# A change to a kernel

A Trainium2 kernel in raw Bass. Each change is traced through the code before it is run; then its result is given, and at the end why.

## The inputs

The reference program's inputs, by name, type and shape:

~~~text
dense_ctx: float32 [2048, 16]
ids: int32 [2048, 32]
tbl_0: float32 [12500, 64]
tbl_1: float32 [1000, 64]
tbl_2: float32 [12500, 64]
tbl_3: float32 [1250, 64]
tbl_4: float32 [1250, 64]
tbl_5: float32 [12500, 64]
tbl_6: float32 [12500, 64]
tbl_7: float32 [12500, 64]
tbl_8: float32 [1250, 64]
tbl_9: float32 [1000, 64]
tbl_10: float32 [12500, 64]
tbl_11: float32 [12500, 64]
tbl_12: float32 [1000, 64]
tbl_13: float32 [1250, 64]
tbl_14: float32 [125000, 64]
tbl_15: float32 [12500, 64]
tbl_16: float32 [12500, 64]
tbl_17: float32 [1250, 64]
tbl_18: float32 [12500, 64]
tbl_19: float32 [1250, 64]
tbl_20: float32 [1000, 64]
tbl_21: float32 [125000, 64]
tbl_22: float32 [1000, 64]
tbl_23: float32 [12500, 64]
tbl_24: float32 [1250, 64]
tbl_25: float32 [1000, 64]
tbl_26: float32 [12500, 64]
tbl_27: float32 [1000, 64]
tbl_28: float32 [1250, 64]
tbl_29: float32 [12500, 64]
tbl_30: float32 [12500, 64]
tbl_31: float32 [12500, 64]
W_top1: float32 [272, 512]
b_top1: float32 [512]
W_top2: float32 [512, 256]
b_top2: float32 [256]
W_top3: float32 [256, 1]
L0_rec_kernel: float32 [64, 496, 64]
L0_rec_W: float32 [256, 496]
L0_rec_b: float32 [256]
~~~

## The kernel

This version passes the check below. Lines that stand in the diff are not repeated here, as marked.

~~~python
from contextlib import ExitStack
import concourse.bass as bass
from concourse import mybir
NUM_FIELDS = 32
EMB = 64
BATCH = 2048
NUM_PAIRS = NUM_FIELDS * (NUM_FIELDS - 1) // 2
DENSE = 16
D1 = 256
H1 = 512
H2 = 256
# ... lines 12 to 39 stand in the diff
    def pair(r, c):
        return r * NUM_FIELDS - r * (r + 1) // 2 + c - r - 1
    slots = [0] * (2 * NBLOCKS)
    for n, (c, j) in enumerate(BLOCKS):
        at = (n // 64) * P + (n % 4) * 32 + 2 * ((n // 4) % 16)
        slots[at] = pair(2 * j, c)
        slots[at + 1] = slots[at] if single(c, j) else pair(2 * j + 1, c)
    return slots
def block_pairs():
    def pair(r, c):
        return r * NUM_FIELDS - r * (r + 1) // 2 + c - r - 1
    out = []
# ... lines 52 to 57 stand in the diff
    i32 = mybir.dt.int32
    u32 = mybir.dt.uint32
    ALU = mybir.AluOpType
    ACT = mybir.ActivationFunctionType
    split_kernel = nc.dram_tensor("split_kernel", (PIECES, P, PIECE), fp32, kind="Internal").ap()
    with ExitStack() as ctx:
        def sb(name, shape, dt=fp32):
            return ctx.enter_context(nc.sbuf_tensor(name, shape, dt))
        def psum(name, shape):
            return ctx.enter_context(nc.psum_tensor(name, shape, fp32))
        def sem(name):
# ... lines 69 to 79 stand in the diff
        ident = sb("ident", [P, P])
        pair_sel = sb("pair_sel", [P, 62])
        w_slots_sb = sb("w_slots_sb", [P, NGROUPS, D1])
        w1_sb = sb("w1_sb", [P, 2, H1])
        w1_dense_sb = sb("w1_dense_sb", [DENSE, H1])
        w2_sb = sb("w2_sb", [P, H1 // P, H2])
        w3_sb = sb("w3_sb", [P, H2 // P])
        l0_b_sb = sb("l0_b_sb", [P, D1 // P])
# ... lines 88 to 191 stand in the diff
                (w2_sb[:], w_top2.rearrange("(g p) n -> p g n", p=P)),
                (w3_sb[:], w_top3),
# ... lines 194 to 257 stand in the diff
            nc.vector.memset(pair_sel[:], 0.0).then_inc(s_consts, 1)
# ... lines 259 to 365 stand in the diff
    from concourse.bass_utils import run_bass_kernel_spmd
    nc = bacc.Bacc("TRN2", target_bir_lowering=False, num_devices=1)
    arrays = {}
    def give(name, a):
        a = np.ascontiguousarray(a)
        arrays[name] = a
        return nc.dram_tensor(name, a.shape, mybir.dt.from_np(a.dtype), kind="ExternalInput").ap()
    def columns(v):
        return np.asarray(v).reshape(-1, P).T
    tables = [give(f"table_{f}", inputs[f"tbl_{f}"]) for f in range(NUM_FIELDS)]
    ids = give("ids", inputs["ids"])
    dense_t = give("dense_t", np.asarray(inputs["dense_ctx"]).T)
    k = np.asarray(inputs["L0_rec_kernel"])
    kernel_blocks = give("kernel_blocks", k[:, block_pairs(), :].reshape(EMB, NBLOCKS * P))
    w_slots = give("w_slots", np.asarray(inputs["L0_rec_W"]).T[slot_pairs()])
    l0_b = give("l0_b", columns(inputs["L0_rec_b"]))
    w_top1 = give("w_top1", inputs["W_top1"])
    b_top1 = give("b_top1", columns(inputs["b_top1"]))
    w_top2 = give("w_top2", inputs["W_top2"])
    b_top2 = give("b_top2", columns(inputs["b_top2"]))
    w_top3 = give("w_top3", columns(inputs["W_top3"]))
    out = nc.dram_tensor("out", (1, BATCH), mybir.dt.float32, kind="ExternalOutput").ap()
    build(nc, tables, ids, dense_t, kernel_blocks, w_slots, l0_b, w_top1, b_top1, w_top2, b_top2, w_top3, out)
    r = run_bass_kernel_spmd(nc, [arrays], core_ids=[0])
    return np.asarray(r.results[0]["out"]).reshape(BATCH, 1)
~~~

## The check

Each version is built for the chip and then run in the instruction-level simulator with its race detector on. The run must end, and the outputs must be finite and agree with the reference within bounds. A version can fail by a data race, a semaphore race, a deadlock, NaN or inf, wrong values, a read of memory that it has not written, or a refusal by the build. The simulator fills memory that was never written with NaN and refuses most reads of bytes that still belong to an earlier tile. The race detector takes semaphore waits and drains, with what follows from them, as order. Queue order serves between TensorE's matmuls and transposes, except in the row-tile case below; on another engine it does not order a compute instruction's write after an earlier compute instruction's read, whatever the distance. It also counts as data races, when nothing orders them, two engines on one PSUM bank and 32-partition quadrant, reads included; two matmuls from different row tiles of one tiling mode into one bank and quadrant; and two Pool instructions in which different Q7 cores both read or both write the same 16 partitions, the cores being counted from each operand's start partition. A wait on an engine's compute instruction covers its earlier compute instructions. Most reads of SBUF or PSUM bytes last written under another tensor's name are refused, padding included.

## Change 1, to the kernel above

~~~diff
--- before.py
+++ after.py
@@ -12,28 +12,30 @@
 P = 128
 CHUNK = 512
 NCHUNKS = BATCH // CHUNK
-NPAIRS = NUM_FIELDS // 2
 TILES = CHUNK // P
+NDOUBLES = NUM_FIELDS // 2
 BLOCKS = [(c, j) for c in range(1, NUM_FIELDS) for j in range((c + 1) // 2)]
 NBLOCKS = len(BLOCKS)
-NDUOS = NBLOCKS // 2
 NQUADS = NBLOCKS // 4
-NGROUPS = NBLOCKS // 64
-QUADS_PER_GROUP = NQUADS // NGROUPS
+GROUP = 64
+NGROUPS = NBLOCKS // GROUP
+GROUP_QUADS = GROUP // 4
 FIRST_BLOCK = {c: next(n for n, b in enumerate(BLOCKS) if b[0] == c) for c in range(1, NUM_FIELDS)}
 LAST_BLOCK = {c: max(n for n, b in enumerate(BLOCKS) if b[0] == c) for c in range(1, NUM_FIELDS)}
 PIECE = 1024
-PIECES = NBLOCKS * P // PIECE
-DUOS_PER_PIECE = PIECE // P // 2
-K_SLOTS = 8
-RAW_SLOTS = 2
-M_SLOTS = 6
+PIECE_BLOCKS = PIECE // P
+PIECES = NBLOCKS // PIECE_BLOCKS
+K_SLOTS = 4
+RAW_SLOTS = 3
+M_SLOTS = 8
 X_SLOTS = 3
+T_BANKS = 4
+TP_BANKS = 2
+SUM_BANKS = 2
 LEAD = 4
-T_DUOS = 2
-TP_BANKS = 2
-RED_BANKS = 2
-MLP_OUTS = 9
+LAYER_TERMS = [NGROUPS] * 2 + [3] * 4 + [4] * 2 + [2]
+NOUTS = len(LAYER_TERMS)
+Z_OUTS, H1_OUTS, H2_OUTS = 2, 6, 8
 def single(c, j):
     return 2 * j + 1 == c
 def slot_pairs():
@@ -52,6 +54,65 @@
     for c, j in BLOCKS:
         out += [pair(2 * j, c), pair(2 * j if single(c, j) else 2 * j + 1, c)]
     return out
+def prod_slot(n):
+    return n // 4 % X_SLOTS
+LAYER_PHASES = [(0, 1, 2), (3, 4, 5, 6), (7, 8)]
+def layer_phase(k):
+    return next(g for g, outs in enumerate(LAYER_PHASES) if k in outs)
+def layer_bank(k):
+    return (layer_phase(k) + 1) % SUM_BANKS
+def turn_steps():
+    tail = FIRST_BLOCK[NUM_FIELDS - 1]
+    early = {tail + 1: [("transpose", 0)], tail + 3: [("split", 0)], tail + 5: [("transpose", 1)],
+             tail + 7: [("split", 1)], tail + 9: [("transpose", 2)], tail + 11: [("split", 2)]}
+    ahead = {0: [("transpose", 3), ("split", 3)]}
+    for j in range(4, NDOUBLES):
+        n = FIRST_BLOCK[2 * j - LEAD]
+        ahead.setdefault(n, []).append(("transpose", j))
+        ahead.setdefault(n + 2, []).append(("split", j))
+    terms = {}
+    for g, outs in enumerate(LAYER_PHASES):
+        quad = g * GROUP_QUADS + 2
+        for k in outs:
+            for term in range(LAYER_TERMS[k]):
+                terms[quad] = (k, term)
+                quad += 1
+    steps = []
+    for back, blocks in ((1, range(tail, NBLOCKS)), (0, range(tail))):
+        for n in blocks:
+            for kind, j in (early if back else ahead).get(n, []):
+                steps.append((kind, 0, j))
+            steps.append(("block", back, n))
+            if n % 4 == 3:
+                quad = n // 4
+                steps.append(("sum", back, quad - 1) if quad else ("sum", 1, NQUADS - 1))
+                if not back and quad in terms:
+                    steps.append(("layer", 1, terms[quad]))
+    return steps
+def first_turn_steps():
+    steps = [("piece", 0, p) for p in range(K_SLOTS - 1)]
+    p = K_SLOTS - 1
+    for kind, back, n in turn_steps():
+        if back:
+            continue
+        if kind == "block" and p < PIECES and n == (p - K_SLOTS + 1) * PIECE_BLOCKS + 2:
+            steps.append(("piece", 0, p))
+            p += 1
+        steps.append((kind, back, n))
+    while p < PIECES:
+        steps.append(("piece", 0, p))
+        p += 1
+    return steps
+def last_turn_steps():
+    return [step for step in turn_steps() if step[1]]
+def run_turns(engine, turn):
+    turn(0, first_turn_steps())
+    with engine.Fori(1, NCHUNKS) as i:
+        turn(i, turn_steps())
+    turn(NCHUNKS, last_turn_steps())
+def wait(engine, semaphore, count):
+    if not (isinstance(count, int) and count <= 0):
+        engine.wait_ge(semaphore, count)
 def build(nc, tables, ids, dense_t, kernel_blocks, w_slots, l0_b, w_top1, b_top1, w_top2, b_top2, w_top3, out):
     fp32 = mybir.dt.float32
     fp32r = mybir.dt.float32r
@@ -69,11 +130,10 @@
             return ctx.enter_context(nc.semaphore(name))
         k_ring = sb("k_ring", [P, K_SLOTS, PIECE], fp32r)
         k_raw = sb("k_raw", [EMB, RAW_SLOTS, PIECE])
-        k_split = sb("k_split", [P, RAW_SLOTS, PIECE], fp32r)
-        emb = sb("emb", [P, NPAIRS, TILES, 2, EMB])
-        emb_t = sb("emb_t", [P, NUM_FIELDS // 2, CHUNK])
+        emb = sb("emb", [P, NDOUBLES, TILES, 2, EMB])
+        emb_t = sb("emb_t", [P, NDOUBLES, CHUNK])
+        parts = sb("parts", [P, TP_BANKS, 2, CHUNK], fp32r)
         mov = sb("mov", [P, M_SLOTS, 2, CHUNK], fp32r)
-        parts = sb("parts", [P, TP_BANKS, 2, CHUNK], fp32r)
         prod = sb("prod", [P, X_SLOTS, 4, CHUNK])
         ids_sb = sb("ids_sb", [P, BATCH // P, NUM_FIELDS], i32)
         ids_now = sb("ids_now", [P, TILES, NUM_FIELDS], i32)
@@ -88,104 +148,91 @@
         b1_sb = sb("b1_sb", [P, H1 // P])
         b2_sb = sb("b2_sb", [P, H2 // P])
         dense_sb = sb("dense_sb", [DENSE, CHUNK])
-        act_a = sb("act_a", [P, 4, CHUNK])
-        act_b = sb("act_b", [P, 2, CHUNK])
-        y_sb = sb("y_sb", [1, CHUNK])
-        bilinear = psum("bilinear", [P, 2 * T_DUOS, CHUNK])
+        sums_sb = sb("sums_sb", [P, NGROUPS, CHUNK])
+        h1_sb = sb("h1_sb", [P, H1 // P, CHUNK])
+        zh2_sb = sb("zh2_sb", [P, 2, CHUNK])
+        y_sb = sb("y_sb", [1, BATCH])
+        bilinear = psum("bilinear", [P, T_BANKS, CHUNK])
         transposed = psum("transposed", [P, TP_BANKS, CHUNK])
-        pair_sums = psum("pair_sums", [P, RED_BANKS, CHUNK])
+        sums = psum("sums", [P, SUM_BANKS, CHUNK])
         s_ids = sem("s_ids")
         s_weights = sem("s_weights")
         s_consts = sem("s_consts")
-        s_consts_pool = sem("s_consts_pool")
+        s_ident = sem("s_ident")
         s_ids_now = sem("s_ids_now")
         s_raw = [sem(f"s_raw{n}") for n in range(RAW_SLOTS)]
         s_k_hi = sem("s_k_hi")
         s_k_lo = sem("s_k_lo")
-        s_k_stored = [sem(f"s_k_stored{n}") for n in range(RAW_SLOTS)]
+        s_k_stored = [sem(f"s_k_stored{n}") for n in range(K_SLOTS)]
         s_k_loaded = [sem(f"s_k_loaded{n}") for n in range(K_SLOTS)]
         s_gathered = [sem(f"s_gathered{f}") for f in range(NUM_FIELDS)]
         s_emb_open = sem("s_emb_open")
         s_transposed = sem("s_transposed")
+        s_emb_t = sem("s_emb_t")
         s_hi = sem("s_hi")
         s_lo = sem("s_lo")
         s_mov = sem("s_mov")
-        s_emb_t = sem("s_emb_t")
         s_bilinear = sem("s_bilinear")
         s_prod = sem("s_prod")
         s_summed = sem("s_summed")
         s_sums_out = sem("s_sums_out")
         s_dense = sem("s_dense")
-        s_mlp = sem("s_mlp")
-        s_mlp_act = sem("s_mlp_act")
+        s_layer = sem("s_layer")
+        s_layer_out = sem("s_layer_out")
         s_stored = sem("s_stored")
-        CREDITS = [
-            (s_transposed, NPAIRS),
-            (s_bilinear, DUOS_PER_PIECE * K_SLOTS),
-            (s_prod, T_DUOS),
-            (s_summed, X_SLOTS),
-            (s_sums_out, RED_BANKS),
-            (s_lo, TP_BANKS),
-            (s_emb_t, TP_BANKS),
-        ]
-        transposed0, bilinear0, prod0, summed0, sums_out0 = (n for _, n in CREDITS[:5])
-        lo0, emb_t0 = TP_BANKS, TP_BANKS
-        def prepared_before(duo):
-            pairs = []
-            for j in range(NPAIRS):
-                at = 0 if 2 * j <= LEAD else FIRST_BLOCK[2 * j - LEAD] // 2
-                if at == duo:
-                    pairs.append(j)
-            return pairs
+        NMOV = NUM_FIELDS - 1
         block = ctx.enter_context(nc.Block())
         @block.sync
         def _(sp):
             sp.dma_start(ids_sb[:], ids.rearrange("(t p) f -> p t f", p=P)).then_inc(s_ids, 16)
-            for p in range(PIECES):
-                if p >= RAW_SLOTS:
-                    sp.wait_ge(s_k_lo, p - RAW_SLOTS + 1)
-                sp.dma_start(k_raw[:, p % RAW_SLOTS, :],
-                             kernel_blocks[:, p * PIECE:(p + 1) * PIECE]).then_inc(s_raw[p % RAW_SLOTS], 16)
-                if p >= 1:
-                    sp.wait_ge(s_k_lo, p)
-                    sp.dma_start(split_kernel[p - 1], k_split[:, (p - 1) % RAW_SLOTS, :].bitcast(fp32)).then_inc(
-                        s_k_stored[(p - 1) % RAW_SLOTS], 16)
-            sp.wait_ge(s_k_lo, PIECES)
-            sp.dma_start(split_kernel[PIECES - 1], k_split[:, (PIECES - 1) % RAW_SLOTS, :].bitcast(fp32)).then_inc(
-                s_k_stored[(PIECES - 1) % RAW_SLOTS], 16)
-            with sp.Fori(0, NCHUNKS) as i:
-                sp.wait_ge(s_mlp, i * MLP_OUTS)
+            for p in range(PIECES + RAW_SLOTS):
+                if p < PIECES:
+                    wait(sp, s_k_lo, p - RAW_SLOTS + 1)
+                    sp.dma_start(k_raw[:, p % RAW_SLOTS, :],
+                                 kernel_blocks[:, p * PIECE:(p + 1) * PIECE]).then_inc(s_raw[p % RAW_SLOTS], 16)
+                q = p - RAW_SLOTS
+                if q >= 0:
+                    sp.wait_ge(s_k_lo, q + 1)
+                    sp.dma_start(split_kernel[q], k_ring[:, q % K_SLOTS, :].bitcast(fp32)).then_inc(
+                        s_k_stored[q % K_SLOTS], 16)
+            sp.dma_start(dense_sb[:], dense_t[:, 0:CHUNK]).then_inc(s_dense, 16)
+            with sp.Fori(1, NCHUNKS) as i:
+                for p in range(PIECES):
+                    sp.wait_ge(s_bilinear, i * NBLOCKS + PIECE_BLOCKS * (p - K_SLOTS + 1))
+                    sp.wait_ge(s_k_stored[p % K_SLOTS], 16 * (PIECES // K_SLOTS))
+                    sp.dma_start(k_ring[:, p % K_SLOTS, :].bitcast(fp32), split_kernel[p]).then_inc(
+                        s_k_loaded[p % K_SLOTS], 16)
+                sp.wait_ge(s_layer, (i - 1) * NOUTS + H1_OUTS)
                 sp.dma_start(dense_sb[:], dense_t[:, bass.ds(i * CHUNK, CHUNK)]).then_inc(s_dense, 16)
-                for p in range(PIECES):
-                    sp.wait_ge(s_bilinear, i * NDUOS + DUOS_PER_PIECE * (p + 1))
-                    sp.wait_ge(s_k_stored[p % RAW_SLOTS], 16 * (p // RAW_SLOTS + 1))
-                    sp.dma_start(k_ring[:, p % K_SLOTS, :].bitcast(fp32), split_kernel[p]).then_inc(s_k_loaded[p % K_SLOTS], 16)
-                sp.wait_ge(s_mlp_act, i * MLP_OUTS + MLP_OUTS)
-                sp.dma_start(out[:, bass.ds(i * CHUNK, CHUNK)], y_sb[:]).then_inc(s_stored, 16)
-            sp.wait_ge(s_stored, 16 * NCHUNKS)
+            sp.wait_ge(s_layer_out, NCHUNKS * NOUTS)
+            sp.dma_start(out, y_sb[:]).then_inc(s_stored, 16)
+            sp.wait_ge(s_stored, 16)
         @block.gpsimd
         def _(pool):
             pool.wait_ge(s_consts, 1)
             nc.gpsimd.affine_select(out=ident[:], in_=ident[:], compare_op=ALU.not_equal, fill=1.0,
-                                    base=0, pattern=[[-1, P]], channel_multiplier=1).then_inc(s_consts_pool, 1)
+                                    base=0, pattern=[[-1, P]], channel_multiplier=1).then_inc(s_ident, 1)
             pool.wait_ge(s_ids, 16)
-            with pool.Fori(0, NCHUNKS) as i:
+            def gather_chunk(i):
                 for f in range(NUM_FIELDS):
-                    pool.wait_ge(s_gathered[f], i * (16 * TILES))
+                    wait(pool, s_gathered[f], i * (16 * TILES))
                 nc.gpsimd.tensor_copy(ids_now[:], ids_sb[:, bass.ds(i * TILES, TILES), :]).then_inc(s_ids_now, 1)
                 pool.wait_ge(s_ids_now, i + 1)
                 for f in range(NUM_FIELDS):
                     if f % 2 == 0:
-                        pool.wait_ge(s_transposed, i * NPAIRS + f // 2 + 1)
+                        wait(pool, s_transposed, (i - 1) * NDOUBLES + f // 2 + 1)
                         pool.sem_inc(s_emb_open, 1)
                     for t in range(TILES):
                         nc.gpsimd.indirect_dma_start(
                             emb[:, f // 2, t, f % 2, :], None, tables[f],
                             bass.IndirectOffsetOnAxis(ap=ids_now[:, t, f:f + 1].bitcast(u32), axis=0),
                         ).then_inc(s_gathered[f], 16)
+            gather_chunk(0)
+            with pool.Fori(1, NCHUNKS) as i:
+                gather_chunk(i)
         @block.scalar
         def _(act):
-            for dst, src in (
+            weights = (
                 (w_slots_sb[:], w_slots.rearrange("(g p) n -> p g n", p=P)),
                 (w1_sb[:], w_top1[0:D1, :].rearrange("(g p) n -> p g n", p=P)),
                 (w1_dense_sb[:], w_top1[D1:D1 + DENSE, :]),
@@ -194,64 +241,77 @@
                 (l0_b_sb[:], l0_b),
                 (b1_sb[:], b_top1),
                 (b2_sb[:], b_top2),
-            ):
+            )
+            for dst, src in weights:
                 act.dma_start(dst, src).then_inc(s_weights, 16)
-            for p in range(PIECES):
-                q = p % RAW_SLOTS
-                act.wait_ge(s_raw[q], 16 * (p // RAW_SLOTS + 1))
-                if p >= RAW_SLOTS:
-                    act.wait_ge(s_k_stored[q], 16 * (p // RAW_SLOTS))
-                nc.scalar.activation(k_split[0:EMB, q, :], k_raw[:, q, :], ACT.Copy).then_inc(s_k_hi, 1)
-            act.wait_ge(s_weights, 16 * 8)
-            with act.Fori(0, NCHUNKS) as i:
-                def prepare(j):
-                    act.wait_ge(s_transposed, i * NPAIRS + transposed0 + j + 1)
-                    if j == 0:
-                        act.wait_ge(s_prod, i * NDUOS + prod0)
-                    bank = j % TP_BANKS
-                    nc.scalar.activation(emb_t[:, j, :], transposed[:, bank, :], ACT.Copy).then_inc(s_emb_t, 1)
-                    if j >= TP_BANKS:
-                        act.wait_ge(s_mov, i * NUM_FIELDS + 2 * (j - TP_BANKS + 1))
+            act.wait_ge(s_weights, 16 * len(weights))
+            def split_piece(p):
+                slot = p % K_SLOTS
+                act.wait_ge(s_raw[p % RAW_SLOTS], 16 * (p // RAW_SLOTS + 1))
+                wait(act, s_bilinear, PIECE_BLOCKS * (p - K_SLOTS + 1))
+                wait(act, s_k_stored[slot], 16 * (p // K_SLOTS))
+                nc.scalar.activation(k_ring[0:EMB, slot, :], k_raw[:, p % RAW_SLOTS, :],
+                                     ACT.Copy).then_inc(s_k_hi, 1)
+            def transposed_out(i, j):
+                bank = j % TP_BANKS
+                act.wait_ge(s_transposed, i * NDOUBLES + j + 1)
+                wait(act, s_mov, i * NMOV + 2 * (j - TP_BANKS) + 1)
+                nc.scalar.activation(parts[:, bank, 0, :], transposed[:, bank, :], ACT.Copy).then_inc(s_hi, 1)
+                wait(act, s_prod, (i - 1) * NBLOCKS + FIRST_BLOCK[NUM_FIELDS - 1] + j + 1)
+                nc.scalar.activation(emb_t[:, j, :], transposed[:, bank, :], ACT.Copy).then_inc(s_emb_t, 1)
+            def spread(i, j):
+                bank = j % TP_BANKS
+                act.wait_ge(s_hi, i * NDOUBLES + j + 1)
+                act.wait_ge(s_lo, i * NDOUBLES + j + 1)
+                for f in (2 * j, 2 * j + 1):
+                    if f == 0:
+                        continue
+                    if f > M_SLOTS:
+                        act.wait_ge(s_bilinear, i * NBLOCKS + LAST_BLOCK[f - M_SLOTS] + 1)
                     else:
-                        act.wait_ge(s_mov, i * NUM_FIELDS)
-                    nc.scalar.activation(parts[:, bank, 0, :], transposed[:, bank, :], ACT.Copy).then_inc(s_hi, 1)
-                    act.wait_ge(s_hi, i * NPAIRS + j + 1)
-                    act.wait_ge(s_lo, i * NPAIRS + lo0 + j + 1)
-                    for f in (2 * j, 2 * j + 1):
-                        if f > M_SLOTS:
-                            last = LAST_BLOCK[f - M_SLOTS] // 2
-                            act.wait_ge(s_bilinear, i * NDUOS + bilinear0 + last + 1)
-                        half = slice((f % 2) * EMB, (f % 2 + 1) * EMB)
-                        for to in (slice(0, EMB), slice(EMB, P)):
-                            ins = nc.scalar.activation(mov[to, f % M_SLOTS, :, :],
-                                                       parts[half, bank, :, :].bitcast(fp32), ACT.Copy)
-                        ins.then_inc(s_mov, 1)
-                for duo in range(NDUOS):
-                    for j in prepared_before(duo):
-                        prepare(j)
-                    if (duo + 1) % (2 * QUADS_PER_GROUP) == 0:
-                        g = duo // (2 * QUADS_PER_GROUP)
-                        if g == 0:
-                            act.wait_ge(s_mlp, i * MLP_OUTS)
-                        act.wait_ge(s_summed, i * NQUADS + summed0 + QUADS_PER_GROUP * (g + 1))
-                        nc.scalar.activation(act_a[:, g, :], pair_sums[:, g % RED_BANKS, :],
-                                             ACT.Copy).then_inc(s_sums_out, 1)
-                def finish(k, dst, bias, func):
-                    act.wait_ge(s_mlp, i * MLP_OUTS + k + 1)
-                    rows = dst.shape[0]
-                    if bias is None:
-                        act.wait_ge(s_stored, i * 16)
-                        ins = nc.scalar.activation(dst, bilinear[0:rows, k % 4, :], func)
-                    else:
-                        ins = nc.scalar.activation(dst, bilinear[0:rows, k % 4, :], func, bias=bias)
-                    ins.then_inc(s_mlp_act, 1)
-                for m in range(2):
-                    finish(m, act_b[:, m, :], l0_b_sb[:, m:m + 1], ACT.Identity)
-                for m in range(4):
-                    finish(2 + m, act_a[:, m, :], b1_sb[:, m:m + 1], ACT.Relu)
-                for m in range(2):
-                    finish(6 + m, act_b[:, m, :], b2_sb[:, m:m + 1], ACT.Relu)
-                finish(8, y_sb[:], None, ACT.Copy)
+                        old = f - M_SLOTS + NUM_FIELDS
+                        wait(act, s_bilinear, (i - 1) * NBLOCKS + LAST_BLOCK.get(old, -1) + 1)
+                    half = slice((f % 2) * EMB, (f % 2 + 1) * EMB)
+                    nc.scalar.activation(mov[0:EMB, f % M_SLOTS, :, :], parts[half, bank, :, :].bitcast(fp32),
+                                         ACT.Copy)
+                    nc.scalar.activation(mov[EMB:P, f % M_SLOTS, :, :], parts[half, bank, :, :].bitcast(fp32),
+                                         ACT.Copy).then_inc(s_mov, 1)
+            def group_out(i, g):
+                act.wait_ge(s_summed, i * NQUADS + GROUP_QUADS * (g + 1))
+                if g == 0:
+                    wait(act, s_layer, (i - 1) * NOUTS + Z_OUTS)
+                nc.scalar.activation(sums_sb[:, g, :], sums[:, g % SUM_BANKS, :], ACT.Copy).then_inc(s_sums_out, 1)
+            def layer_out(i, k):
+                act.wait_ge(s_layer, i * NOUTS + k + 1)
+                source = sums[:, layer_bank(k), :]
+                if k < Z_OUTS:
+                    nc.scalar.activation(zh2_sb[:, k, :], source, ACT.Identity,
+                                         bias=l0_b_sb[:, k:k + 1]).then_inc(s_layer_out, 1)
+                elif k < H1_OUTS:
+                    m = k - Z_OUTS
+                    nc.scalar.activation(h1_sb[:, m, :], source, ACT.Relu,
+                                         bias=b1_sb[:, m:m + 1]).then_inc(s_layer_out, 1)
+                elif k < H2_OUTS:
+                    m = k - H1_OUTS
+                    nc.scalar.activation(zh2_sb[:, m, :], source, ACT.Relu,
+                                         bias=b2_sb[:, m:m + 1]).then_inc(s_layer_out, 1)
+                else:
+                    nc.scalar.activation(y_sb[:, bass.ds(i * CHUNK, CHUNK)], source[0:1, :],
+                                         ACT.Copy).then_inc(s_layer_out, 1)
+            def turn(now, steps):
+                for kind, back, n in steps:
+                    i = now - back
+                    if kind == "piece":
+                        split_piece(n)
+                    elif kind == "transpose":
+                        transposed_out(i, n)
+                    elif kind == "split":
+                        spread(i, n)
+                    elif kind == "sum" and (n + 1) % GROUP_QUADS == 0:
+                        group_out(i, n // GROUP_QUADS)
+                    elif kind == "layer" and n[1] == LAYER_TERMS[n[0]] - 1:
+                        layer_out(i, n[0])
+            run_turns(act, turn)
         @block.vector
         def _(dve):
             nc.vector.memset(ident[:], 0.0).then_inc(s_consts, 1)
@@ -259,107 +319,116 @@
             dve.wait_ge(s_consts, 2)
             nc.vector.memset(pair_sel[0:EMB, 30:31], 1.0).then_inc(s_consts, 1)
             nc.vector.memset(pair_sel[EMB:P, 31:32], 1.0).then_inc(s_consts, 1)
-            for s, n in CREDITS:
-                dve.sem_inc(s, n)
-            for p in range(PIECES):
-                q = p % RAW_SLOTS
+            def split_piece(p):
+                slot = p % K_SLOTS
                 dve.wait_ge(s_k_hi, p + 1)
-                nc.vector.tensor_tensor(k_split[EMB:P, q, :], k_raw[:, q, :], k_split[0:EMB, q, :].bitcast(fp32),
-                                        ALU.subtract).then_inc(s_k_lo, 1)
-            with dve.Fori(0, NCHUNKS) as i:
-                def prepare(j):
-                    bank = j % TP_BANKS
-                    dve.wait_ge(s_hi, i * NPAIRS + j + 1)
-                    nc.vector.tensor_tensor(parts[:, bank, 1, :], transposed[:, bank, :],
-                                            parts[:, bank, 0, :].bitcast(fp32), ALU.subtract).then_inc(s_lo, 1)
-                for duo in range(NDUOS):
-                    for j in prepared_before(duo):
-                        prepare(j)
-                    (_, j0), (c1, j1) = BLOCKS[2 * duo:2 * duo + 2]
-                    if duo == 0 or BLOCKS[2 * duo - 1][0] != c1:
-                        dve.wait_ge(s_emb_t, i * NPAIRS + emb_t0 + c1 // 2 + 1)
-                    if duo % 2 == 0:
-                        dve.wait_ge(s_summed, i * NQUADS + duo // 2 + 1)
-                    dve.wait_ge(s_bilinear, i * NDUOS + bilinear0 + duo + 1)
-                    other = emb_t[:, j0, :]
-                    both = bass.AP(tensor=other.tensor, offset=other.offset,
-                                   ap=[list(other.ap[0]), [(j1 - j0) * CHUNK, 2], [1, CHUNK]])
-                    at = (duo // 2) % X_SLOTS
-                    b = 2 * (duo % 2)
-                    nc.vector.tensor_tensor(prod[:, at, b:b + 2, :], bilinear[:, b:b + 2, :], both,
-                                            ALU.mult).then_inc(s_prod, 1)
+                nc.vector.tensor_tensor(k_ring[EMB:P, slot, :], k_raw[:, p % RAW_SLOTS, :],
+                                        k_ring[0:EMB, slot, :].bitcast(fp32), ALU.subtract).then_inc(s_k_lo, 1)
+            def split_double(i, j):
+                bank = j % TP_BANKS
+                dve.wait_ge(s_hi, i * NDOUBLES + j + 1)
+                nc.vector.tensor_tensor(parts[:, bank, 1, :], transposed[:, bank, :],
+                                        parts[:, bank, 0, :].bitcast(fp32), ALU.subtract).then_inc(s_lo, 1)
+            def multiply(i, n):
+                c, j = BLOCKS[n]
+                if n == FIRST_BLOCK[c]:
+                    dve.wait_ge(s_emb_t, i * NDOUBLES + c // 2 + 1)
+                if n % 4 == 0:
+                    wait(dve, s_summed, i * NQUADS + n // 4 - X_SLOTS + 1)
+                dve.wait_ge(s_bilinear, i * NBLOCKS + n + 1)
+                nc.vector.tensor_tensor(prod[:, prod_slot(n), n % 4, :], bilinear[:, n % T_BANKS, :],
+                                        emb_t[:, j, :], ALU.mult).then_inc(s_prod, 1)
+            def turn(now, steps):
+                for kind, back, n in steps:
+                    i = now - back
+                    if kind == "piece":
+                        split_piece(n)
+                    elif kind == "split":
+                        split_double(i, n)
+                    elif kind == "block":
+                        multiply(i, n)
+            run_turns(dve, turn)
         @block.tensor
         def _(pe):
             pe.wait_ge(s_consts, 4)
-            pe.wait_ge(s_consts_pool, 1)
+            pe.wait_ge(s_ident, 1)
             pe.wait_ge(s_weights, 16 * 8)
-            with pe.Fori(0, NCHUNKS) as i:
-                def prepare(j):
-                    pe.wait_ge(s_gathered[2 * j], (i + 1) * (16 * TILES))
-                    pe.wait_ge(s_gathered[2 * j + 1], (i + 1) * (16 * TILES))
-                    pe.wait_ge(s_emb_t, i * NPAIRS + j + 1)
-                    pe.wait_ge(s_lo, i * NPAIRS + j + 1)
-                    for t in range(TILES):
-                        last = nc.tensor.transpose(transposed[:, j % TP_BANKS, t * P:(t + 1) * P],
-                                                   emb[:, j, t, :, :], ident[:])
-                    last.then_inc(s_transposed, 1)
-                def sum_quad(quad):
-                    g, pos = divmod(quad, QUADS_PER_GROUP)
-                    if pos == 0:
-                        pe.wait_ge(s_sums_out, i * NGROUPS + g + 1)
-                    pe.wait_ge(s_prod, i * NDUOS + prod0 + 2 * quad + 2)
-                    for b in sorted(range(4), key=lambda b: single(*BLOCKS[4 * quad + b])):
-                        c, j = BLOCKS[4 * quad + b]
-                        rows = EMB if single(c, j) else P
-                        last = nc.tensor.matmul(pair_sums[32 * b:32 * b + 32, g % RED_BANKS, :],
-                                                pair_sel[0:rows, 30 - 2 * pos:62 - 2 * pos],
-                                                prod[0:rows, quad % X_SLOTS, b, :],
-                                                start=pos == 0, stop=pos == QUADS_PER_GROUP - 1,
-                                                tile_position=(0, 32 * b))
-                    last.then_inc(s_summed, 1)
-                pe.wait_ge(s_mlp_act, i * MLP_OUTS)
-                for duo in range(NDUOS):
-                    for j in prepared_before(duo):
-                        prepare(j)
-                    piece = duo // DUOS_PER_PIECE
-                    if duo % DUOS_PER_PIECE == 0:
-                        pe.wait_ge(s_k_loaded[piece % K_SLOTS],
-                                   (i * (PIECES // K_SLOTS) + piece // K_SLOTS + 1) * 16)
-                    pe.wait_ge(s_prod, i * NDUOS + duo + 1)
-                    for n in (2 * duo, 2 * duo + 1):
-                        c, j = BLOCKS[n]
-                        if n == FIRST_BLOCK[c]:
-                            pe.wait_ge(s_mov, i * NUM_FIELDS + c + 1)
-                        col = n * P % PIECE
-                        weights = k_ring[:, piece % K_SLOTS, col:col + P]
-                        for part in range(2):
-                            last = nc.tensor.matmul(bilinear[:, n % 4, :], weights, mov[:, c % M_SLOTS, part, :],
-                                                    start=part == 0, stop=part == 1)
-                    last.then_inc(s_bilinear, 1)
-                    if duo % 2 == 1 and duo >= 3:
-                        sum_quad(duo // 2 - 1)
-                sum_quad(NQUADS - 1)
-                def layer(k, terms, rows=P):
-                    if k >= 4:
-                        pe.wait_ge(s_mlp_act, i * MLP_OUTS + k - 3)
-                    for n, (w, x) in enumerate(terms):
-                        last = nc.tensor.matmul(bilinear[0:rows, k % 4, :], w, x, start=n == 0,
-                                                stop=n == len(terms) - 1)
-                    last.then_inc(s_mlp, 1)
-                pe.wait_ge(s_sums_out, (i + 1) * NGROUPS + sums_out0)
-                for m in range(2):
-                    layer(m, [(w_slots_sb[:, g, m * P:(m + 1) * P], act_a[:, g, :]) for g in range(NGROUPS)])
-                pe.wait_ge(s_dense, (i + 1) * 16)
-                pe.wait_ge(s_mlp_act, i * MLP_OUTS + 2)
-                for m in range(4):
-                    cols = slice(m * P, (m + 1) * P)
-                    layer(2 + m, [(w1_dense_sb[:, cols], dense_sb[:])]
-                          + [(w1_sb[:, g, cols], act_b[:, g, :]) for g in range(2)])
-                pe.wait_ge(s_mlp_act, i * MLP_OUTS + 6)
-                for m in range(2):
-                    layer(6 + m, [(w2_sb[:, g, m * P:(m + 1) * P], act_a[:, g, :]) for g in range(4)])
-                pe.wait_ge(s_mlp_act, i * MLP_OUTS + 8)
-                layer(8, [(w3_sb[:, g:g + 1], act_b[:, g, :]) for g in range(2)], rows=1)
+            def transpose_double(i, j):
+                pe.wait_ge(s_gathered[2 * j], (i + 1) * (16 * TILES))
+                pe.wait_ge(s_gathered[2 * j + 1], (i + 1) * (16 * TILES))
+                wait(pe, s_emb_t, i * NDOUBLES + j - TP_BANKS + 1)
+                wait(pe, s_lo, i * NDOUBLES + j - TP_BANKS + 1)
+                for t in range(TILES):
+                    last = nc.tensor.transpose(transposed[:, j % TP_BANKS, t * P:(t + 1) * P],
+                                               emb[:, j, t, :, :], ident[:])
+                last.then_inc(s_transposed, 1)
+            def bilinear_block(now, i, n):
+                c, j = BLOCKS[n]
+                piece = n // PIECE_BLOCKS
+                slot = piece % K_SLOTS
+                if n % PIECE_BLOCKS == 0 or n == FIRST_BLOCK[NUM_FIELDS - 1]:
+                    if isinstance(i, int) and i == 0:
+                        pe.wait_ge(s_k_lo, piece + 1)
+                    else:
+                        pe.wait_ge(s_k_loaded[slot], ((i - 1) * (PIECES // K_SLOTS) + piece // K_SLOTS + 1) * 16)
+                if n == FIRST_BLOCK[c]:
+                    pe.wait_ge(s_mov, i * NMOV + c)
+                wait(pe, s_prod, i * NBLOCKS + n - T_BANKS + 1)
+                col = n % PIECE_BLOCKS * P
+                for part in range(2):
+                    last = nc.tensor.matmul(bilinear[:, n % T_BANKS, :], k_ring[:, slot, col:col + P],
+                                            mov[:, c % M_SLOTS, part, :], start=part == 0, stop=part == 1)
+                last.then_inc(s_bilinear, 1)
+            def sum_quad(i, quad):
+                g, pos = divmod(quad, GROUP_QUADS)
+                if pos == 0:
+                    wait(pe, s_sums_out, i * NGROUPS + g - SUM_BANKS + 1)
+                    outs = sum(layer_phase(k) < g for k in range(NOUTS))
+                    wait(pe, s_layer_out, (i - 1) * NOUTS + outs)
+                pe.wait_ge(s_prod, i * NBLOCKS + 4 * quad + 4)
+                for b in sorted(range(4), key=lambda b: single(*BLOCKS[4 * quad + b])):
+                    rows = EMB if single(*BLOCKS[4 * quad + b]) else P
+                    last = nc.tensor.matmul(sums[32 * b:32 * b + 32, g % SUM_BANKS, :],
+                                            pair_sel[0:rows, 30 - 2 * pos:62 - 2 * pos],
+                                            prod[0:rows, prod_slot(4 * quad), b, :],
+                                            start=pos == 0, stop=pos == GROUP_QUADS - 1,
+                                            tile_position=(0, 32 * b))
+                last.then_inc(s_summed, 1)
+            def layer(i, k, term):
+                last_term = term == LAYER_TERMS[k] - 1
+                if term == 0:
+                    pe.wait_ge(s_sums_out, (i + 1) * NGROUPS + layer_phase(k))
+                    if k:
+                        pe.wait_ge(s_layer_out, i * NOUTS + k)
+                if k < Z_OUTS:
+                    weights, x = w_slots_sb[:, term, k * P:(k + 1) * P], sums_sb[:, term, :]
+                elif k < H1_OUTS:
+                    cols = slice((k - Z_OUTS) * P, (k - Z_OUTS + 1) * P)
+                    if term == 0:
+                        pe.wait_ge(s_dense, (i + 1) * 16)
+                        weights, x = w1_dense_sb[:, cols], dense_sb[:]
+                    else:
+                        weights, x = w1_sb[:, term - 1, cols], zh2_sb[:, term - 1, :]
+                elif k < H2_OUTS:
+                    weights, x = w2_sb[:, term, (k - H1_OUTS) * P:(k - H1_OUTS + 1) * P], h1_sb[:, term, :]
+                else:
+                    weights, x = w3_sb[:, term:term + 1], zh2_sb[:, term, :]
+                last = nc.tensor.matmul(sums[0:weights.shape[1], layer_bank(k), :], weights, x,
+                                        start=term == 0, stop=last_term)
+                if last_term:
+                    last.then_inc(s_layer, 1)
+            def turn(now, steps):
+                for kind, back, n in steps:
+                    i = now - back
+                    if kind == "transpose":
+                        transpose_double(i, n)
+                    elif kind == "block":
+                        bilinear_block(now, i, n)
+                    elif kind == "sum":
+                        sum_quad(i, n)
+                    elif kind == "layer":
+                        layer(i, *n)
+            run_turns(pe, turn)
 def kernel(**inputs):
     import numpy as np
     import concourse.bacc as bacc
~~~

### Trace

1. The diff, in order.
 - Constants: K_SLOTS 8→4, RAW_SLOTS 2→3, M_SLOTS 6→8, T_BANKS 4, LAYER_TERMS.
 - Step lists: each turn runs blocks 240..255 of the former chunk, then 0..239 of its own.
 - SBUF: `k_split` goes. `parts`, `sums_sb`, `h1_sb`, `zh2_sb` and a whole-batch `y_sb` appear or move. PSUM `sums` replaces `pair_sums` and takes the layers.
 - Semaphores: CREDITS go; `s_ident`, `s_layer`, `s_layer_out` come in.
 - sync: the split goes through `k_ring`, with new load waits.
 - gpsimd: the first gather is peeled.
 - scalar: `transposed_out` and `spread` replace `prepare`; the hi copy and the `emb_t` copy change places.
 - vector: `split_double`, and `multiply` per block.
 - tensor: transposes, blocks, sums and layers interleaved.

2. Does SBUF fit? Bytes per partition: k_ring 16384, k_raw 12288, emb 32768, emb_t 32768, parts 8192, mov 32768, prod 24576, in all 159744. ids_sb 2048, ids_now 512, ident 512 and pair_sel 248 make 3320. w_slots, w1 and w2 make 12288, w1_dense 2048, the small columns 40, dense 2048, sums_sb 8192, h1_sb 8192, zh2_sb 4096, y_sb 8192. Total 208160 against about 208 KiB by the Trainium skill's SBUF page, so it fits. PSUM is 4+2+2 = 8 banks, exactly full.

3. Does block 240 of chunk 0, run in turn 1, read piece 30 before its split? There `i` is an expression, so the wait is `s_k_loaded` >= ((0-1)*8+7+1)*16 = 0, which holds nothing. Pieces 30 and 31 are split at steps n = 218 and 226. Block 240 also waits `s_prod` >= 237. The DVE's multiply 236 comes after split_piece(31) on its queue, and a wait covers earlier instructions. The DVE itself waited `s_k_hi` 32. Ordered.

4. Ring reload, i = 1. p = 0 waits `s_bilinear` >= 232, so piece 28 in slot 0 has been used; p = 3 waits 256, p = 4 waits 264. `s_k_stored` >= 128 means all 8 stores of the slot. The PE wait for piece 0 is 16, for piece 31 it is 128. Within the first turn, `split_piece(4)` waits 8 blocks and one store, and the counts match.

5. `mov` reuse across chunks. f = 8 sits in slot 0, last held by field 24, but `old` = 32 gives only (i-1)*256. `spread(i, 3)` at n = 0 comes earlier on the ACT queue and its f = 7 waits (i-1)*256+256, past every block of the former chunk. That closes it.

6. `parts` reuse across chunks. `transposed_out(i, 0)` waits `s_mov` >= i*31-3, while field 29 of the former chunk is count i*31-2. One short. However, it first waits `s_transposed` i*16+1; PE transposes (i, 0) after block 240 of chunk i-1, which waited `s_mov` (i-1)*31+31. So the reads by spread 14 and 15 are finished. For j = 2 and i = 0 the wait is 1, which is field 1 alone. The reuse across chunks is closed by the PE path.

7. `emb_t[:, j]` rewrite: the last reader is block 240+j, and the wait is (i-1)*256+240+j+1. Exact.

8. Who reads the bank `transposed[:, bank]`? ACT, in order:
 `act.wait_ge(s_transposed, ...)`, then `activation(parts[:, bank, 0, :], transposed[:, bank, :], ACT.Copy).then_inc(s_hi, 1)`, then `activation(emb_t[:, j, :], transposed[:, bank, :], ACT.Copy).then_inc(s_emb_t, 1)`.
 DVE: `dve.wait_ge(s_hi, i * NDOUBLES + j + 1)`, then `tensor_tensor(parts[:, bank, 1, :], transposed[:, bank, :], ...)`.
 The removed code made the `emb_t` copy first and the hi copy second, so the DVE's wait on `s_hi` covered both ACT reads. Now it covers only the first. Is the second ACT read ordered against the DVE's read?

9. First turn, j = 0, bank 0. The `s_mov` wait is -3 and the `s_prod` wait is -256+241 = -15, so both are skipped. ACT ends the hi copy (`s_hi` = 1) and goes on to the `emb_t` copy of bank 0. The DVE has done pieces 0 to 2; its next step is `split_double(0, 0)`, released at `s_hi` >= 1, reading bank 0. It does not wait on `s_emb_t`: its first such wait is in `multiply` at block 0, later. ACT does not wait on `s_lo` until `spread(0, 0)`, after the `emb_t` copy. PE is not between them. Neither order is enforced in either direction.

10. A middle trip, i = 1, j = 4. The transpose step is at n = 4, the split step at n = 6. The DVE multiplies 4 and 5 before its split, and its waits there are `s_bilinear` and the `s_emb_t` of field 4 (j = 2). None carries the `emb_t` copy of j = 4. The last trip, j = 15, has the same gap. The Trainium skill's PSUM page says that ScalarE-read with VectorE-read on one bank and quadrant collides, even where both only read, and that neither is stalled. All four quadrants of the bank are shared here.

11. `bilinear` bank n % 4: PE waits `s_prod` n-3, so the DVE read of the same bank is finished. `prod` reuse waits `s_summed` n//4-2 for three slots. Both hold.

12. `sums` banks. Phase 0 layers use bank 1 at quads 2..12, while group 0 fills bank 0. Layer 0 waits `s_sums_out` (i+1)*4, where group 3's bank 1 has been evacuated. Group 1 (quad 16) waits `s_layer_out` 3 for outputs 0..2. Phase 1 uses bank 0 at quads 18..30 after `s_sums_out` +1; group 2 at quad 32 waits 7. Phase 2 uses bank 1 at quads 34..39. ACT reads each output before the next layer through `s_layer_out`. Consistent, and no cycle appears.

13. `dense_sb` is reloaded after `s_layer` (i-1)*9+6, past the last first-layer output, and PE waits (i+1)*16. `y_sb` is stored once after 36 outputs. Sound.

14. Weighing. The off-by-one in step 6 and the zero wait in step 3 are both covered elsewhere. What remains is the unordered pair of PSUM reads, ACT's `emb_t` copy against the DVE's subtract. It is met at the first transposed double. The values would be right in simple execution, since both only read, so the forecast is a report from the race detector as a bank conflict.

Verdict before the run: it fails with a data race (chance of passing: 4 in 100).

### Result

The version failed with a data race.

~~~text
PsumBankConflict: PSUM bank conflict (core 0): DVE READ(transposed) and the earlier Activation READ(transposed) both use PSUM bank 4, partitions 0-31, and nothing orders them: the earlier instruction is Activation instruction #13 and engine DVE is only synchronized with Activation instructions through #12.
Prior Instruction I-1294 : ACT Activation out=[dt.float32@emb_t_set:[[8192, 128], [1, 512]]] in=[dt.float32@transposed_set:[[1024, 128], [1, 512]], 0, 1, 0] func=ActivationFunctionType.Copy  update:S[s_emb_t]++1
Current Instruction I-2066 : DVE TensorTensor wait:S[s_hi]>=1 out=[dt.float32r@parts_set+512:[[2048, 128], [1, 512]]] in=[dt.float32@transposed_set:[[1024, 128], [1, 512]], dt.float32@parts_set:[[2048, 128], [1, 512]]] op=AluOpType.subtract  update:S[s_lo]++1
~~~

## Trying a fix

Steps 8 to 10 found it: DVE's I-2066 waits `s_hi` >= 1, Activation #12; I-1294, #13, still reads bank 4. `split_double` needs `s_emb_t`. Step 12 missed a hidden deadlock: in the last turn i = 3, phase 1 needs `s_sums_out` 17, phase 2 needs 18; only 16 come.

~~~diff
--- before.py
+++ after.py
@@ -327,5 +327,5 @@
             def split_double(i, j):
                 bank = j % TP_BANKS
-                dve.wait_ge(s_hi, i * NDOUBLES + j + 1)
+                dve.wait_ge(s_emb_t, i * NDOUBLES + j + 1)
                 nc.vector.tensor_tensor(parts[:, bank, 1, :], transposed[:, bank, :],
                                         parts[:, bank, 0, :].bitcast(fp32), ALU.subtract).then_inc(s_lo, 1)
@@ -398,5 +398,6 @@
                 last_term = term == LAYER_TERMS[k] - 1
                 if term == 0:
-                    pe.wait_ge(s_sums_out, (i + 1) * NGROUPS + layer_phase(k))
+                    later = 0 if isinstance(i, int) else layer_phase(k)
+                    pe.wait_ge(s_sums_out, (i + 1) * NGROUPS + later)
                     if k:
                         pe.wait_ge(s_layer_out, i * NOUTS + k)
~~~

The `s_emb_t` wait covers both ACT reads and the hi write. Its copy needs multiply 240+j, which precedes split j on the DVE queue even for j = 0 to 2, so no cycle arises. In the last turn `i` is a plain integer and the layer wait becomes 16, after which both banks are evacuated; looped turns keep their counts. A fault in the long interleaving that neither message nor trace has shown remains the risk. Chance of passing: 88 in 100.

The patched version failed with a data race.

~~~text
RaceCondition: Single-core race (core 0)
WRITE(prod) without proper synchronization with prior op READ(prod) which is PE instruction #853, but this WRITE is only synchronized with PE instructions through #846.
Prior Instruction I-5502 :  PE Matmult wait:S[s_prod]>=R[PE_tmp_5499] out=[dt.float32@sums_set+512:[[1024, 32], [1, 512]]] in=[dt.float32@prod_set:[[6144, 128], [1, 512]], dt.float32@pair_sel_set:[[62, 128], [1, 32]]] start_tensor_calc=False stop_tensor_calc=True tile_size=(128, 32) tile_position=(0, 0) 
Current Instruction I-2843 : DVE TensorTensor wait:S[s_bilinear]>=R[DVE_tmp_2840] out=[dt.float32@prod_set:[[6144, 128], [1, 512]]] in=[dt.float32@bilinear_set:[[2048, 128], [1, 512]], dt.float32@emb_t_set:[[8192, 128], [1, 512]]] op=AluOpType.mult  update:S[s_prod]++1
~~~

### A second try, on top of the first

The first fault is gone; one it hid shows, which the trace's step 11 missed. I-5502 is the first matmul of `sum_quad` 63: group 3 is in `sums` bank 1, stop is set, `prod` is slot 0. I-2843 is multiply 0 of the next chunk, also slot 0, since 63 and 0 both give 0 modulo `X_SLOTS` = 3, while 64 quads are no multiple of 3. Its `s_summed` wait is i*64-2, which ends at quad 61. Its `s_bilinear` wait reaches block 0, #846; blocks 1 to 3 take #847 to #852, and #853 is the sum. Quad 0 therefore needs i*64. Quads 1 and 2 follow 61 and 62 in slots 1 and 2 and are covered. A floor of 0 on the offset supplies it without moving slots.

~~~diff
--- before.py
+++ after.py
@@ -335,5 +335,5 @@
                     dve.wait_ge(s_emb_t, i * NDOUBLES + c // 2 + 1)
                 if n % 4 == 0:
-                    wait(dve, s_summed, i * NQUADS + n // 4 - X_SLOTS + 1)
+                    wait(dve, s_summed, i * NQUADS + max(n // 4 - X_SLOTS + 1, 0))
                 dve.wait_ge(s_bilinear, i * NBLOCKS + n + 1)
                 nc.vector.tensor_tensor(prod[:, prod_slot(n), n % 4, :], bilinear[:, n % T_BANKS, :],
~~~

Quad 0 now waits for sum 63. PE reaches that sum after blocks 0 to 3, and block 3 needs only `s_prod` i*256, the former chunk's end, so four `bilinear` banks let PE pass without multiply 0: no cycle. Fields 1 to 3 were spread in the tail. The first turn still skips the wait, later quads keep theirs, and the other rings divide their counts or have explicit waits. The last-turn counts have not been reached by a run, and carry the remaining risk. Chance of passing: 88 in 100.

The patched version passed the check.

The pass bears out the three repairs together: both races are gone and the run ends. The last-turn hang was never run unpatched, so its hunk has no test alone, and the patched version was not run on a chip. The patch cures the faults. It gives up the overlap of the DVE's subtract with ACT's `emb_t` copy, and of multiply 0 with sum 63. "later quads keep theirs" is false: quad 1's wait rises from i*64-1 to i*64, which quad 0 already awaited.

## Why change 1 failed

The deciding rule for the first race is in the check and in the Trainium skill's PSUM page: two engines on one bank and quadrant need an order, reads included. The page measured ScalarE reads against VectorE reads as an error with mostly wrong data, so an overlap harms a chip too. Before the change the hi copy came last, and its `s_hi` covered both ACT reads.

For `prod`, a slot may be rewritten only after its last reader. A ring whose length does not divide a chunk's count needs its wait recounted at the chunk's edge. Formerly PE ran `sum_quad(NQUADS - 1)` before the next chunk's blocks, so the `s_bilinear` wait covered it.

The trace in hindsight. Steps 8 to 10 decided the first race and named the reported pair.

Step 11's "`prod` reuse waits `s_summed` n//4-2 for three slots. Both hold." is false for `prod` at quad 0 of a later chunk; the second run reported that race.

Step 12's "Consistent, and no cycle appears" misses the last turn, where `s_sums_out` stops at 16 and outputs 3 to 6 ask for 17. PE would stop there (not run without its hunk). The patched version asks for 16 when `i` is a plain integer.

Step 13's "stored once after 36 outputs" falls with it: `s_layer_out` would stop at 27+3 = 30. So do step 14's "What remains is the unordered pair" and "The values would be right".

Step 10's list of waits omits the `s_summed` >= 63 wait at block 4, which does not order the pair either.

To carry over. When two reads of one PSUM bank on one engine change places, check which of them the other engine's semaphore wait now covers, even if both engines only read. When work of one chunk moves into the next, recount each ring's reuse at the chunk's edge, above all where its length does not divide the chunk's count. When a loop's last trip is peeled and drops steps, recount each wait that expects increments from them.
